# A change to a kernel

A Trainium2 kernel in raw Bass. Each change is traced through the code before it is run; then its result is given, and at the end why.

## The inputs

The reference program's inputs, by name, type and shape:

~~~text
x: float32 [2, 1024, 256]
ctx_1024: float32 [2, 64, 256]
mask_Bx1x1xS2_ff0: float32 [2, 1, 1, 64]
L0_attn_fwd_norm: float32 [256]
L0_attn_fwd_inproj: float32 [1024, 256]
L0_attn_fwd_convw: float32 [512, 4]
L0_attn_fwd_convb: float32 [512]
L0_attn_fwd_xproj: float32 [96, 512]
L0_attn_fwd_dtw: float32 [512, 64]
L0_attn_fwd_dtb: float32 [512]
L0_attn_fwd_Alog: float32 [512, 16]
L0_attn_fwd_Dp: float32 [512]
L0_attn_fwd_outproj: float32 [256, 512]
L0_attn_bwd_norm: float32 [256]
L0_attn_bwd_inproj: float32 [1024, 256]
L0_attn_bwd_convw: float32 [512, 4]
L0_attn_bwd_convb: float32 [512]
L0_attn_bwd_xproj: float32 [96, 512]
L0_attn_bwd_dtw: float32 [512, 64]
L0_attn_bwd_dtb: float32 [512]
L0_attn_bwd_Alog: float32 [512, 16]
L0_attn_bwd_Dp: float32 [512]
L0_attn_bwd_outproj: float32 [256, 512]
L0_attn_normf: float32 [256]
L0_xattn_Wq: float32 [256, 256]
L0_xattn_Wk: float32 [256, 256]
L0_xattn_Wv: float32 [256, 256]
L0_xattn_Wo: float32 [256, 256]
L0_ffn_ln1_g: float32 [256]
L0_ffn_ln1_b: float32 [256]
L0_ffn_ln2_g: float32 [256]
L0_ffn_ln2_b: float32 [256]
L0_ffn_w_qkv: float32 [256, 768]
L0_ffn_w_o: float32 [256, 256]
L0_ffn_w_gate: float32 [256, 8]
L0_ffn_w1: float32 [8, 256, 1024]
L0_ffn_b1: float32 [8, 1024]
L0_ffn_w2: float32 [8, 1024, 256]
L0_ffn_b2: float32 [8, 256]
L1_attn_norm_w: float32 [256]
L1_attn_in_proj_w: float32 [1024, 256]
L1_attn_conv_w: float32 [512, 1, 4]
L1_attn_conv_b: float32 [512]
L1_attn_x_proj_w: float32 [48, 512]
L1_attn_dt_proj_w: float32 [512, 16]
L1_attn_dt_proj_b: float32 [512]
L1_attn_A_log: float32 [512, 16]
L1_attn_D: float32 [512]
L1_attn_out_proj_w: float32 [256, 512]
L1_xattn_Wq: float32 [256, 256]
L1_xattn_bq: float32 [256]
L1_xattn_Wk: float32 [256, 256]
L1_xattn_bk: float32 [256]
L1_xattn_Wv: float32 [256, 256]
L1_xattn_bv: float32 [256]
L1_xattn_Wo: float32 [256, 256]
L1_xattn_bo: float32 [256]
L1_ffn_cn_w1: float32 [256, 256]
L1_ffn_cn_b1: float32 [256]
L1_ffn_cn_w2: float32 [256, 128]
L1_ffn_cn_b2: float32 [128]
L1_ffn_cn_w3: float32 [128, 64]
L1_ffn_cn_b3: float32 [64]
L1_ffn_cn_w4: float32 [64, 1]
L1_ffn_cn_b4: float32 [1]
L1_ffn_gc_w1: float32 [256, 128]
L1_ffn_gc_b1: float32 [128]
L1_ffn_gc_w2: float32 [128, 64]
L1_ffn_gc_b2: float32 [64]
L1_ffn_gc_w3: float32 [64, 1]
L1_ffn_gc_b3: float32 [1]
L1_ffn_adaptive_range: float32 [1]
~~~

## The kernel

This version passes the check below. Parts that the changes do not touch are left out, as marked.

~~~python
from contextlib import ExitStack
import concourse.bass as bass
from concourse import mybir
F32 = mybir.dt.float32
BF16 = mybir.dt.bfloat16
ACT = mybir.ActivationFunctionType
ALU = mybir.AluOpType
AX = mybir.AxisListType
P = 128
B, S, D = 2, 1024, 256
T = B * S
KD = D // P
# ... lines 13 to 16 left out
EB = EI // P
NS = 16
TAPS = 4
# ... lines 20 to 31 left out
        self.core, self.stack = core, ExitStack()
# ... lines 33 to 40 left out
        core = self.core
# ... lines 42 to 87 left out
def norm(core, consts, src, dst, center, weight=None, bias=None, add_to=None, prefetch=()):
# ... lines 89 to 180 left out
def mixers(core, consts, xn, res, x, runs, post, source=None):
# ... lines 182 to 186 left out
    with core.scope() as s:
# ... lines 188 to 191 left out
        taps = s.sb("taps", [P, EB * TAPS, P])
# ... lines 193 to 202 left out
        pad = s.sb("pad", [P, EB, CH + TAPS - 1])
# ... lines 204 to 213 left out
        rows_d = core.nc.dram_tensor(f"{first}_rows", (2, 2 * NS, CH), F32, kind="Internal").ap()
# ... lines 215 to 222 left out
        xn_ready, res_ready = s.sem("xn_ready"), s.sem("res_ready")
        work_ready = [s.sem("work_ready0"), s.sem("work_ready1")]
        work_free = [s.sem("work_free0"), s.sem("work_free1")]
        a_ready, x_scaled, z_scaled, front = s.sem("a_ready"), s.sem("x_scaled"), s.sem("z_scaled"), s.sem("front")
        u_ready, gate_ready, soft_step, soft_ready = (s.sem("u_ready"), s.sem("gate_ready"), s.sem("soft_step"),
                                                      s.sem("soft_ready"))
        dt_ready, dx_ready, stored = s.sem("dt_ready"), s.sem("dx_ready"), s.sem("stored")
        row_loaded = [s.sem(f"row_loaded{n}") for n in range(NS // 2)]
        decay_ready, dbu_ready, scanned, kept = (s.sem("decay_ready"), s.sem("dbu_ready"), s.sem("scanned"),
                                                 s.sem("kept"))
        product_ready, product_used, y_read, y_ready = (s.sem("product_ready"), s.sem("product_used"),
                                                        s.sem("y_read"), s.sem("y_ready"))
        product_lent, kept_lent = s.sem("product_lent"), s.sem("kept_lent")
        taps_first_loaded, ln_paired, squares_paired = (s.sem("taps_first_loaded"), s.sem("ln_paired"),
                                                        s.sem("squares_paired"))
        first_x, first_kept, folded, fold_silu = (s.sem("first_x"), s.sem("first_kept"), s.sem("folded"),
                                                  s.sem("fold_silu"))
        soft_abs, half_step, half_ready = s.sem("soft_abs"), s.sem("half_step"), s.sem("half_ready")
        last_gated, last_squared, last_var, last_log, last_rstd, last_scaled = (
            s.sem("last_gated"), s.sem("last_squared"), s.sem("last_var"), s.sem("last_log"), s.sem("last_rstd"),
            s.sem("last_scaled"))
        squared, rstd_ready, normed, x_added = (s.sem("squared"), s.sem("rstd_ready"), s.sem("normed"),
                                                s.sem("x_added"))
        block = s.block()
        tile = {}
# ... lines 248 to 256 stand in the diff
            if g:
                place("out", g - 1, KD)
            if g + 1 < NC:
                place("rows", g + 1, 1)
                place("dt", g + 1, EB)
            if g and g < NC and post is not None:
                place("var", g - 1, 1)
            if g < NC:
                place("gate", g, EB)
            if g + 2 < NC:
                place("x", g + 2, EB)
        def bank(w):
            return psum[:, SCANS + 2 + w % 2, :]
        def at(c):
            return slice(c * CH, (c + 1) * CH)
        def stat(c, var):
            if var:
                return psum[:, SCANS if c == 1 else SCANS + 1, :]
            return psum[:, c % 2, :]
        def first_bank(m):
            return psum[:, SCANS + 2 + m if m < KD else m, :]
        def relu_of(g, e):
            return pad[:, e, 0:CH] if g else dt[:, 1, e, :]
        def tokens(t, k, g):
            r, b, c = CHUNKS[g]
# ... lines 282 to 286 left out
        def _(sp):
            def reload(w, tile_part, key, loaded):
                sp.wait_ge(work_ready[w % 2], w // 2 + 1)
                sp.dma_start(tile_part, key).then_inc(loaded, 16)
            def store_rows(g):
                w = tile["rows", g, 0]
# ... lines 293 to 298 left out
            def load_x(c):
                if source is not None:
                    sp.dma_start(x[:, :, at(c)], dram[source][:, :, at(c)]).then_inc(source_loaded[c], 16)
# ... lines 302 to 304 left out
            for r, run in enumerate(runs):
                sp.dma_start(cols[r][:], dram[f"{run[0]}_cols"]).then_inc(small_loaded, 16)
                sp.dma_start(a_neg[r][:], dram[f"{run[0]}_alog"]).then_inc(small_loaded, 16)
            sp.dma_start(state[:, 0:TAPS * EB], dram[f"{first}_fold"]).then_inc(small_loaded, 16)
            sp.dma_start(taps[:, 0:KD * TAPS, :], dram[f"{first}_taps"][:, 0:KD * TAPS, :]).then_inc(taps_first_loaded, 16)
# ... lines 310 to 314 left out
            sp.dma_start(taps[:, KD * TAPS:, :], dram[f"{first}_taps"][:, KD * TAPS:, :]).then_inc(taps_loaded, 16)
# ... lines 316 to 319 left out
            for g in range(NC):
                if g + 2 < NC and (g + 2) % PER_RUN == 0:
                    name = runs[CHUNKS[g + 2][0]][0]
                    reload(tile["x", g + 1, EB - 1], w_in[:, :, 0:EI], dram[f"{name}_in"][:, :, 0:EI], in_x_loaded)
                    reload(tile["conv", g + 1, EB - 1], taps[:], dram[f"{name}_taps"], taps_loaded)
                    reload(tile["rows", g + 1, 0], w_x[:], dram[f"{name}_x"], x_loaded)
# ... lines 326 to 340 left out
        def _(pe):
            def mean(c):
                if c:
                    pe.wait_ge(ln_paired, c)
                    if c >= 2:
                        pe.wait_ge(ln_centered, c - 1)
                    mm = pe.matmul(stat(c, 0), consts["ones"][:], hc[:, c % 2, :], start=True, stop=True)
                else:
                    if source is not None:
                        pe.wait_ge(source_loaded[0], 16)
                    for k in range(KD):
                        mm = pe.matmul(stat(0, 0), consts["ones"][:], x[:, k, at(0)], start=(k == 0), stop=(k == KD - 1))
                mm.then_inc(ln_mean, 1)
            def variance(c):
                pe.wait_ge(squares_paired, c + 1)
                pe.matmul(stat(c, 1), consts["ones"][:], squares[c % 2][:, 0, :], start=True, stop=True).then_inc(ln_var, 1)
            def late_variance(c, k):
                if k == 0:
                    pe.wait_ge(ln_squared, c + 1)
                    pe.wait_ge(ln_log, 1 if c == 2 else c)
                mm = pe.matmul(stat(c, 1), consts["ones"][:], squares[c % 2][:, k, :], start=(k == 0), stop=(k == KD - 1))
                if k == KD - 1:
                    mm.then_inc(ln_var, 1)
            def first_in_x(m):
                if m == 0:
                    pe.wait_ge(x_scaled, KD)
                    pe.wait_ge(ln_centered, 1)
                for k in range(KD):
                    mm = pe.matmul(first_bank(m), w_in[:, k, m * P:(m + 1) * P], res[:, k, at(0)],
                                   start=(k == 0), stop=(k == KD - 1))
                mm.then_inc(first_x, 1)
            def first_conv(m):
                w = tile["conv", 0, m]
                pe.wait_ge(taps_first_loaded, 16)
                pe.wait_ge(front, 1)
                pe.wait_ge(first_kept, m + 1)
                for j in range(TAPS):
                    mm = pe.matmul(bank(w), taps[:, m * TAPS + j, :], pad[:, m, j:j + CH], start=(j == 0), stop=(j == TAPS - 1))
                mm.then_inc(work_ready[w % 2], 1)
            def first_rows(k, n):
# ... lines 381 to 391 stand in the diff
            def in_x(g, m, k):
                w = tile["x", g, m]
                if k == 0 and m == 0 and g < NCH:
                    pe.wait_ge(xn_ready, g + 1)
                if k == 0:
                    pe.wait_ge(x_scaled, KD * (CHUNKS[g][0] + 1))
                    if w >= 2:
                        pe.wait_ge(work_free[w % 2], w // 2)
                mm = pe.matmul(bank(w), w_in[:, k, m * P:(m + 1) * P], tokens(xn, k, g), start=(k == 0), stop=(k == KD - 1))
                if k == KD - 1:
                    mm.then_inc(work_ready[w % 2], 1)
            def conv(g, m, j):
                w, source = tile["conv", g, m], tile["x", g, m]
                if j == 0:
                    pe.wait_ge(taps_loaded, 16 * (CHUNKS[g][0] + 1))
                    pe.wait_ge(work_free[source % 2], source // 2 + 1)
                    pe.wait_ge(work_free[w % 2], w // 2)
                mm = pe.matmul(bank(w), taps[:, m * TAPS + j, :], pad[:, m, j:j + CH], start=(j == 0), stop=(j == TAPS - 1))
                if j == TAPS - 1:
                    mm.then_inc(work_ready[w % 2], 1)
            def in_z(g, m, k):
                w = tile["gate", g, m]
                if k == 0:
                    pe.wait_ge(z_scaled, KD * (CHUNKS[g][0] + 1))
                    pe.wait_ge(work_free[w % 2], w // 2)
                mm = pe.matmul(bank(w), w_in[:, k, EI + m * P:EI + (m + 1) * P], tokens(xn, k, g),
                               start=(k == 0), stop=(k == KD - 1))
                if k == KD - 1:
                    mm.then_inc(work_ready[w % 2], 1)
            def rows(g, k):
                w = tile["rows", g, 0]
# ... lines 423 to 427 left out
                if k == EB - 1:
                    mm.then_inc(work_ready[w % 2], 1)
            def steps_of(g, m):
                w, source = tile["dt", g, m], tile["rows", g, 0]
                if m == 0:
                    pe.wait_ge(dt_loaded, 16 * (CHUNKS[g][0] + 1))
                    pe.wait_ge(work_free[source % 2], source // 2 + 1)
                pe.wait_ge(work_free[w % 2], w // 2)
                pe.matmul(bank(w), w_dt[:, m * P:(m + 1) * P], xd[0:steps, :], start=True, stop=True)\
                  .then_inc(work_ready[w % 2], 1)
# ... lines 438 to 450 left out
            def out(g, m, k):
# ... lines 452 to 454 left out
                    pe.wait_ge(y_ready, EB * (g + 1))
                    pe.wait_ge(work_free[w % 2], w // 2)
                    if m == 0 and g < NCH:
                        pe.wait_ge(res_ready, KD * (g + 1))
                    pe.matmul(bank(w), consts["ident"][:], tokens(res, m, g), start=True, stop=False)
                mm = pe.matmul(bank(w), w_out[:, k, m * P:(m + 1) * P], dx[:, g % 2, k, :], start=False, stop=(k == EB - 1))
                if k == EB - 1:
                    mm.then_inc(work_ready[w % 2], 1)
            def var(g, k):
                w = tile["var", g, 0]
                if k == 0:
                    pe.wait_ge(squared, g + 1)
                    pe.wait_ge(work_free[w % 2], w // 2)
                mm = pe.matmul(bank(w), consts["ones"][:], square[g % 2][:, k, :], start=(k == 0), stop=(k == KD - 1))
                if k == KD - 1:
                    mm.then_inc(work_ready[w % 2], 1)
            def last_out(m, k):
                w = tile["out", NC - 1, m]
                pe.wait_ge(last_gated, 1) if k == EB - 1 else pe.wait_ge(y_ready, EB * (NC - 1) + k + 1)
                mm = pe.matmul(bank(w), w_out[:, k, m * P:(m + 1) * P], dx[:, (NC - 1) % 2, k, :], start=False, stop=(k == EB - 1))
                if k == EB - 1:
                    mm.then_inc(work_ready[w % 2], 1)
            def last_res(m):
                w = tile["out", NC - 1, m]
                pe.wait_ge(work_free[w % 2], w // 2)
# ... lines 480 to 512 stand in the diff
                        out(g - 1, (i - 16) // EB, i % EB)
                    if g + 1 < NC and 24 <= i < 28:
                        rows(g + 1, i - 24)
                    if g + 1 < NC and i in (30, 31, 34, 35):
                        steps_of(g + 1, (30, 31, 34, 35).index(i))
                    if g and post is not None and 36 <= i < 38:
                        var(g - 1, i - 36)
                    if i in (38, 39) or 42 <= i < 48:
                        in_z(g, (38, 42, 44, 46).index(i - i % KD), i % KD)
                    if g + 2 < NC and 50 <= i < 58:
                        in_x(g + 2, (i - 50) // KD, i % KD)
                    if g == NC - 1 and i in (58, 59):
                        last_res(i - 58)
                    if g == NC - 1 and i in (62, 63):
                        for m in range(KD):
                            last_out(m, i - 62)
            for k in (2, 3):
                for m in range(KD):
                    last_out(m, k)
            if post is not None:
                for m in range(KD):
                    pe.wait_ge(last_squared, m + 1)
                    mm = pe.matmul(psum[:, 0, :], consts["ones"][:], u[:, (NC - 1) % 2, m, :], start=(m == 0), stop=(m == KD - 1))
                mm.then_inc(last_var, 1)
        @block.vector
        def _(dve):
# ... lines 539 to 569 left out
                dve.wait_ge(ln_mean, c + 1)
                dve.tensor_tensor(res[:, :, at(c)], x[:, :, at(c)], stat(c, 0).unsqueeze(1).to_broadcast([P, KD, CH]),
                                  ALU.subtract).then_inc(ln_centered, 1)
            def scale_xn(c):
                dve.wait_ge(rms_rstd_ready, c + 1)
                dve.tensor_tensor(xn[:, :, at(c)], res[:, :, at(c)],
                                  rms_rstd[c % 2].unsqueeze(1).to_broadcast([P, KD, CH]), ALU.mult).then_inc(xn_ready, 1)
            def scale_y(g, m):
                dve.wait_ge(rstd_ready, g + 1)
                dve.scalar_tensor_tensor(out=y[g % 2][:, m, :], in0=y[g % 2][:, m, :], scalar=post[:, m:m + 1], in1=rstd[g % 2],
                                         op0=ALU.mult, op1=ALU.mult).then_inc(normed, 1)
            def scale_first_in(k):
                half = w_in[:, k, 0:EI]
                dve.wait_ge(in_x_loaded, 16)
                dve.tensor_scalar(half, half, runs[0][1][:, k:k + 1], None, ALU.mult).then_inc(x_scaled, 1)
            def keep_first_x(m):
                dve.wait_ge(first_x, m + 1)
                dve.wait_ge(rms_rstd_ready, 1)
                dve.tensor_tensor(pad[:, m, TAPS - 1:TAPS - 1 + CH], first_bank(m), rms_rstd[0], ALU.mult)\
                   .then_inc(first_kept, 1)
            def fold(m, j):
                tap, total_u = state[:, j * EB + m:j * EB + m + 1], u[:, 0, m, :]
                if j == 0:
                    dve.wait_ge(small_loaded, 32 * len(runs) + 16)
                    dve.wait_ge(front, 1)
# ... lines 595 to 601 stand in the diff
                dve.wait_ge(ln_rstd_ready, c + 1)
                dve.tensor_tensor(res[:, :, at(c)], res[:, :, at(c)],
                                  ln_rstd[c % 2].unsqueeze(1).to_broadcast([P, KD, CH]), ALU.mult).then_inc(res_ready, KD)
            def first_relu(m):
                w = tile["dt", 0, m]
                dve.wait_ge(soft_abs, m + 1)
                dve.tensor_scalar(relu_of(0, m), bank(w), cols[0][:, 1, m:m + 1], 0.0, ALU.add, ALU.max)\
                   .then_inc(work_free[w % 2], 1)
            def last_gate():
                e, part = EB - 1, dx[:, (NC - 1) % 2, EB - 1, :]
                dve.wait_ge(gate_ready, NC)
                dve.wait_ge(y_read, NC * EB)
                dve.tensor_tensor(part, part, gate[:, e, :], ALU.mult).then_inc(last_gated, 1)
            def last_scale(m):
                w = tile["out", NC - 1, m]
                dve.wait_ge(last_rstd, 1)
                dve.scalar_tensor_tensor(out=y[(NC - 1) % 2][:, m, :], in0=bank(w), scalar=post[:, m:m + 1],
                                         in1=u[:, (NC - 1) % 2, KD, :], op0=ALU.mult, op1=ALU.mult).then_inc(last_scaled, 1)
            def last_add(m):
                w = tile["out", NC - 1, m]
                if post is not None:
                    dve.wait_ge(last_scaled, m + 1)
                    more = y[(NC - 1) % 2][:, m, :]
                else:
                    dve.wait_ge(work_ready[w % 2], w // 2 + 1)
                    more = bank(w)
                dve.tensor_tensor(tokens(x, m, NC - 1), tokens(x, m, NC - 1), more, ALU.add).then_inc(x_added, 1)
            for k in range(KD):
                scale_first_in(k)
            center(0)
# ... lines 632 to 650 stand in the diff
                dve.wait_ge(work_free[w % 2], w // 2 + 1)
                dve.tensor_tensor(dt[:, 0, e, :], dt[:, 0, e, :], relu_of(0, e), ALU.add).then_inc(dt_ready, 1)
                dve.wait_ge(dt_ready, e + 1)
                dve.tensor_tensor(dx[:, 0, e, :], dt[:, 0, e, :], u[:, 0, e, :], ALU.mult).then_inc(dx_ready, 1)
# ... lines 655 to 662 stand in the diff
                    if i % NS == 3 and unit >= NS:
                        skip(unit // NS - 1)
                    if g and post is not None and i == 46:
                        scale_y(g - 1, 0)
                    if g and post is not None and i == 47:
                        scale_y(g - 1, 1)
            weigh(NC * UNITS - 1)
            skip(NC * EB - 1)
            last_gate()
            if post is not None:
                for m in range(KD):
                    last_scale(m)
            for m in range(KD):
                last_add(m)
        @block.scalar
        def _(act):
            def square_x(c):
                act.wait_ge(ln_centered, c + 1)
                if c >= 2:
                    act.wait_ge(ln_var, c - 1)
                act.activation(squares[c % 2], res[:, :, at(c)], ACT.Square).then_inc(ln_squared, 1)
            def rms_of(c):
                act.wait_ge(ln_var, c + 1)
                if c >= 2:
                    act.wait_ge(xn_ready, c - 1)
                act.activation(rms_rstd[c % 2], stat(c, 1), ACT.Ln, bias=consts["eps"][:, 1:2], scale=1.0 + EPS)\
                   .then_inc(rms_log, 1)
                act.wait_ge(rms_log, c + 1)
                act.activation(rms_rstd[c % 2], rms_rstd[c % 2], ACT.Exp, scale=-0.5).then_inc(rms_rstd_ready, 1)
            def ln_of(c):
                if c >= 2:
                    act.wait_ge(res_ready, KD * (c - 1))
                act.activation(ln_rstd[c % 2], stat(c, 1), ACT.Ln, bias=consts["eps"][:, 0:1]).then_inc(ln_log, 1)
# ... lines 696 to 708 stand in the diff
                w = tile["dt", 0, m]
                act.wait_ge(work_ready[w % 2], w // 2 + 1)
                act.activation(dt[:, 0, m, :], bank(w), ACT.Abs, bias=cols[0][:, 1, m:m + 1]).then_inc(soft_abs, 1)
            def first_relu(m):
                w = tile["dt", 0, m]
                act.activation(relu_of(0, m), bank(w), ACT.Relu, bias=cols[0][:, 1, m:m + 1]).then_inc(work_free[w % 2], 1)
            def first_soft(n):
                half = dt[:, 0, KD * n:KD * n + KD, :]
                act.wait_ge(soft_abs, KD * (n + 1))
                act.activation(half, half, ACT.Exp, scale=-1.0).then_inc(half_step, 1)
                act.wait_ge(half_step, n + 1)
                act.activation(half, half, ACT.Ln, bias=consts["one"][:, 0:1]).then_inc(soft_ready if n else half_ready, 1)
            def store_x(g, m):
                w = tile["x", g, m]
                if m == 0:
                    act.wait_ge(front, g + 1)
                act.wait_ge(work_ready[w % 2], w // 2 + 1)
                act.activation(pad[:, m, TAPS - 1:TAPS - 1 + CH], bank(w), ACT.Copy).then_inc(work_free[w % 2], 1)
            def store_conv(g, m):
                w = tile["conv", g, m]
                if m == 0 and g >= 2:
                    act.wait_ge(y_read, EB * (g - 1))
                act.wait_ge(work_ready[w % 2], w // 2 + 1)
                act.activation(u[:, g % 2, m, :], bank(w), ACT.Identity, bias=cols[CHUNKS[g][0]][:, 0, m:m + 1])\
                   .then_inc(work_free[w % 2], 1)
            def silu_u(g):
                for w in (tile["conv", g, EB - 2], tile["conv", g, EB - 1]):
                    act.wait_ge(work_free[w % 2], w // 2 + 1)
                act.activation(u[:, g % 2, :, :], u[:, g % 2, :, :], ACT.Silu).then_inc(u_ready, 1)
            def store_gate(g, m):
# ... lines 739 to 741 left out
                act.wait_ge(work_ready[w % 2], w // 2 + 1)
# ... lines 743 to 747 left out
            def store_rows(g):
                w = tile["rows", g, 0]
                if g:
                    act.wait_ge(stored, 16 * g)
                act.wait_ge(work_ready[w % 2], w // 2 + 1)
                act.activation(xd[:], bank(w)[0:XD], ACT.Copy).then_inc(work_free[w % 2], 1)
            def store_steps(g, m):
# ... lines 755 to 757 left out
                act.wait_ge(work_ready[w % 2], w // 2 + 1)
# ... lines 759 to 768 left out
            def store_y(g, m):
                for other in (tile["out", g, 0], tile["out", g, 1]):
                    act.wait_ge(work_ready[other % 2], other // 2 + 1)
# ... lines 772 to 777 left out
            def log_var(g):
                w = tile["var", g, 0]
                act.wait_ge(work_ready[w % 2], w // 2 + 1)
# ... lines 781 to 784 left out
                act.activation(rstd[g % 2], rstd[g % 2], ACT.Exp, scale=-0.5).then_inc(rstd_ready, 1)
            def decay(g, i):
                unit = g * UNITS + i
                if i % NS == 0:
                    act.wait_ge(dt_ready, unit // NS + 1)
                if unit >= SCANS and LENT[(unit - SCANS) % UNITS]:
                    act.wait_ge(scanned, unit - SCANS + 1)
                elif unit >= SCANS:
                    last = unit - SCANS
                    act.wait_ge(product_ready, own(last + 1))
                    if CHUNKS[last // UNITS][2] + 1 < BCH:
                        act.activation(state[:, last % UNITS:last % UNITS + 1], psum[:, unit % SCANS, CH - 1:CH], ACT.Copy)\
                           .then_inc(kept, 1)
                        act.wait_ge(kept, (last // UNITS + 1) // 2 * own(UNITS) + own(last % UNITS + 1))
                act.activation(psum[:, unit % SCANS, :], dt[:, g % 2, i // NS, :], ACT.Exp,
                               scale=a_neg[CHUNKS[g][0]][:, i:i + 1]).then_inc(decay_ready, 1)
            act.preload_act_table_set("natural_log_exp_and_others")
            square_x(0)
            square_x(1)
            for c in range(2):
                rms_of(c)
                ln_of(c)
            act.wait_ge(small_loaded, 32 * len(runs) + 16)
            for r in range(len(runs)):
                act.activation(a_neg[r][:], a_neg[r][:], ACT.Exp).then_inc(a_ready, 1)
# ... lines 810 to 838 stand in the diff
                        silu_u(g + 1)
                        act.preload_act_table_set("natural_log_exp_and_others")
                    if g and i in (30, 31):
                        store_y(g - 1, i - 30)
                    if g and post is not None and i == 32:
                        square_y(g - 1)
                    if g + 1 < NC and i == 33:
                        store_rows(g + 1)
                    if g + 1 < NC and i in (36, 37, 40, 41):
                        store_steps(g + 1, (36, 37, 40, 41).index(i))
                    if g + 1 < NC and i == 42:
                        soft_exp(g + 1)
                    if g and post is not None and i == 44:
                        log_var(g - 1)
                    if g + 1 < NC and i == 44:
                        soft_log(g + 1)
                    if g and post is not None and i == 44:
                        exp_var(g - 1)
                    if i in (46, 49, 51, 53):
                        store_gate(g, (46, 49, 51, 53).index(i))
                    if i == 55:
                        silu_gate(g)
                        act.preload_act_table_set("natural_log_exp_and_others")
                    if g + 2 < NC and i in (57, 59, 61, 63):
                        store_x(g + 2, (i - 57) // 2)
            if post is not None:
                tail = u[:, (NC - 1) % 2, :, :]
                for m in range(KD):
                    w = tile["out", NC - 1, m]
                    act.wait_ge(work_ready[w % 2], w // 2 + 1)
                    act.activation(tail[:, m, :], bank(w), ACT.Square).then_inc(last_squared, 1)
                act.wait_ge(last_var, 1)
                act.activation(tail[:, KD, :], psum[:, 0, :], ACT.Ln, bias=consts["eps"][:, 0:1]).then_inc(last_log, 1)
                act.wait_ge(last_log, 1)
                act.activation(tail[:, KD, :], tail[:, KD, :], ACT.Exp, scale=-0.5).then_inc(last_rstd, 1)
        @block.gpsimd
        def _(pool):
            def scale_in(r, z, k):
                half = w_in[:, k, z * EI:(z + 1) * EI]
                pool.wait_ge((in_x_loaded, in_z_loaded)[z], 16 * (r + 1))
                pool.tensor_scalar(half, half, runs[r][1][:, k:k + 1], None, ALU.mult)\
                    .then_inc((x_scaled, z_scaled)[z], 1)
            def scale_res(c):
                pool.wait_ge(xn_ready, c + 1)
                pool.wait_ge(ln_rstd_ready, c + 1)
                for k in range(KD):
                    pool.tensor_tensor(res[:, k, at(c)], res[:, k, at(c)], ln_rstd[c % 2], ALU.mult).then_inc(res_ready, 1)
            def begin_pad(g):
# ... lines 887 to 896 stand in the diff
                    pool.tensor_copy(pad[:, :, 0:TAPS - 1], pad[:, :, CH:CH + TAPS - 1]).then_inc(front, 1)
            def add_relu(g, e):
                pool.wait_ge(soft_ready, g + 1)
                pool.tensor_tensor(dt[:, g % 2, e, :], dt[:, g % 2, e, :], relu_of(g, e), ALU.add).then_inc(dt_ready, 1)
            def times_u(g, e):
                if g >= 2 and e < KD:
                    pool.wait_ge(x_added, KD * (g - 1))
                elif g >= 2 and post is not None:
                    pool.wait_ge(normed, KD * (g - 1))
                elif g >= 2:
                    w = tile["out", g - 2, KD - 1]
                    pool.wait_ge(work_ready[w % 2], w // 2 + 1)
                pool.wait_ge(dt_ready, EB * g + e + 1)
                pool.tensor_tensor(dx[:, g % 2, e, :], dt[:, g % 2, e, :], u[:, g % 2, e, :], ALU.mult).then_inc(dx_ready, 1)
            def times_gate(g, e):
                pool.wait_ge(y_read, EB * g + e + 1)
                pool.wait_ge(gate_ready, g + 1)
                pool.tensor_tensor(dx[:, g % 2, e, :], dx[:, g % 2, e, :], gate[:, e, :], ALU.mult).then_inc(y_ready, 1)
            def add_x(g, m):
                if post is not None:
                    pool.wait_ge(normed, KD * g + m + 1)
                else:
                    w = tile["out", g, m]
                    pool.wait_ge(work_free[w % 2], w // 2 + 1)
                pool.tensor_tensor(tokens(x, m, g), tokens(x, m, g), y[g % 2][:, m, :], ALU.add).then_inc(x_added, 1)
# ... lines 922 to 941 left out
            def pair_x(c):
                if source is not None:
# ... lines 944 to 960 left out
            for g in range(NC):
                for i in range(UNITS):
# ... lines 963 to 975 left out
                    if g + 1 < NC and i in (47, 48, 50, 51):
                        add_relu(g + 1, (47, 48, 50, 51).index(i))
# ... lines 978 to 995 left out
def cross_attention(core, consts, name, x, causal):
    dram = core.dram
    with core.scope() as s:
# ... lines 999 to 1076 left out
        def _(pe):
# ... lines 1078 to 1093 left out
            def mean(c):
                if c < 2:
                    for k in range(KD):
                        mm = pe.matmul(stat_bank(c, 0), consts["ones"][:], x[:, k, at(c)],
                                       start=(k == 0), stop=(k == KD - 1))
                else:
                    if c == 2:
                        pe.wait_ge(log_ready, 2)
                    else:
                        pe.wait_ge(den_log, 2 * (c - 2))
                    pe.wait_ge(x_paired, c - 1)
                    mm = pe.matmul(stat_bank(c, 0), consts["ones"][:], pair[:, 0, :], start=True, stop=True)
                mm.then_inc(mean_ready, 1)
# ... lines 1107 to 1130 left out
            def rows(c, p):
# ... lines 1132 to 1233 left out
            mean(0)
            mean(1)
# ... lines 1236 to 1240 left out
            for c in range(NCH):
                rows(c, 0)
                if c + 1 < NCH:
                    project(c + 1)
                rows(c, 1)
                if c + 2 < NCH:
                    mean(c + 2)
# ... lines 1248 to 1470 left out
def self_attention(core, consts, x, h, res, lns):
    dram = core.dram
    with core.scope() as s:
# ... lines 1474 to 1515 left out
        qk_d = core.nc.dram_tensor("qk_parts", (2, PARTS, H, HD, T), BF16, kind="Internal").ap()
# ... lines 1517 to 1544 left out
        def _(sp):
# ... lines 1546 to 1559 left out
            def load_set(q):
# ... lines 1561 to 1565 left out
                for half in range(2):
                    for r, part in enumerate(QPARTS):
# ... lines 1568 to 1570 left out
                for r, part in enumerate(KPARTS):
# ... lines 1572 to 1594 left out
        def _(pe):
            def mean(c):
                if c >= 2:
                    pe.wait_ge(ln_centered, c - 1)
                for k in range(KD):
                    mm = pe.matmul(banks[:, MEANS[c], :], consts["ones"][:], x[:, k, tok(c)],
                                   start=(k == 0), stop=(k == KD - 1))
                mm.then_inc(ln_mean, 1)
# ... lines 1603 to 1711 left out
            mean(0)
            mean(1)
# ... lines 1714 to 1717 left out
            mean(2)
            mean(3)
# ... lines 1720 to 1738 left out
            for q in range(NSETS):
                for u in range(NU):
                    first, count = before(q, u), before(q, u + 1) - before(q, u)
                    for j in range(HH):
                        weight_tile(q, u, j)
                        for i in range(first + j * count // HH, first + (j + 1) * count // HH):
# ... lines 1745 to 1892 left out
        def _(act):
            def square_x(c):
                act.wait_ge(ln_centered, c + 1)
                if c >= 2:
                    act.wait_ge(ln_var, c - 1)
                act.activation(square[:, c % 2, :, :], res[:, :, tok(c)], ACT.Square).then_inc(ln_squared, 1)
# ... lines 1899 to 1929 left out
            square_x(0)
            square_x(1)
            rstd_of(0)
            rstd_of(1)
            for c in range(NCH):
                for m in range(4):
# ... lines 1936 to 1938 left out
                    if c < 2 and m == 1 + c:
                        square_x(c + 2)
# ... lines 1941 to 2013 left out
NR = NB * NSL // P
XR = 4
def experts(core, consts, h, res, x, routing, loaded):
    dram = core.dram
    with core.scope() as s:
        NT = B * QT
        NP = 2 * NT
        w_gate, b2, before, again, sizes, order, ahead, iota, part = (
            routing[key] for key in ("gate", "b2", "before", "again", "sizes", "order", "ahead", "iota", "part"))
# ... lines 2023 to 2025 left out
        shifted, prob, rank, kept, gate, picked, mask, count = (small[:, n] for n in range(8))
# ... lines 2027 to 2039 left out
        source, empty, shift = s.sb("source", [P, NR]), s.sb("empty", [P, NR]), s.sb("shift", [P, NR])
# ... lines 2041 to 2060 left out
        ht_d = core.nc.dram_tensor("moe_in_rows", (T, D), F32, kind="Internal").ap()
        ys_d = core.nc.dram_tensor("moe_out_rows", (2 * T + NB * NSL, D), F32, kind="Internal").ap()
# ... lines 2063 to 2211 left out
        def _(dve):
# ... lines 2213 to 2243 left out
            running = count.rearrange("p t e -> p (t e)")
# ... lines 2245 to 2282 left out
            link(dve.tensor_copy(source[:], held[:, 1, :]))
            link(dve.scalar_tensor_tensor(out=source[:], in0=held[:, 2, :], scalar=float(P), in1=source[:],
                                          op0=ALU.mult, op1=ALU.add))
            link(dve.tensor_scalar(shift[:], source[:], T - 0.5, -float(T), ALU.is_ge, ALU.mult))
            link(dve.tensor_tensor(shift[:], shift[:], source[:], ALU.add))
# ... lines 2288 to 2290 left out
            link(dve.tensor_tensor(source[:], empty[:], source[:], ALU.add))
            dve.tensor_copy(target[:], source[:]).then_inc(target_ready, 1)
# ... lines 2293 to 2403 left out
def coupling(core, consts, r, x, out):
    dram = core.dram
    CYCLES = 3
    with core.scope() as s:
# ... lines 2408 to 2418 left out
        mean = s.sb("mean", [P, KD, B])
# ... lines 2420 to 2450 left out
        def _(pe):
# ... lines 2452 to 2483 left out
            for q in range(KD):
                mm = pe.matmul(psum[:, 7, 0:B], g1[:, q, :], mean[:, q, :], start=(q == 0), stop=(q == KD - 1))
# ... lines 2486 to 2547 left out
        def _(dve):
            count = [1]
            def link(ins):
                count[0] += 1
                ins.then_inc(step, 1)
                dve.wait_ge(step, count[0])
# ... lines 2554 to 2556 left out
            dve.tensor_reduce(mean[:], r[:].rearrange("p k (b t) -> p k b t", b=B), AX.X, ALU.add).then_inc(step, 1)
# ... lines 2558 to 2583 left out
def rows(a):
    return a.reshape(-1, P, a.shape[-1]).transpose(1, 0, 2)
def mamba_arrays(name, inproj, xproj, dtw, outproj, convw, convb, dtb, skip, alog, rank):
# ... lines 2587 to 2589 left out
    taps = np.zeros((P, EB * TAPS, P), np.float32)
    taps[np.arange(P), :, np.arange(P)] = convw.reshape(EB, P, TAPS).transpose(1, 0, 2).reshape(P, EB * TAPS)
    x[BC0:XD] = xproj[rank:].reshape(2, NS, EI).transpose(1, 0, 2).reshape(2 * NS, EI)
    return {
        f"{name}_in": rows(inproj.T), f"{name}_x": rows(x.T), f"{name}_dt": dtw.T,
        f"{name}_out": rows(outproj.T),
# ... lines 2596 to 2599 left out
def xattn_arrays(name, i, p, transposed, biased):
# ... lines 2601 to 2604 left out
    return {name + "_w": np.stack([rows(m) for m in w], 1), name + "_bias": np.stack([cols(v, KD) for v in (bq, bk, bo)], 1),
            name + "_v_bias": bv[None]}
def layout(i):
    a = {"xT": rows(i["x"].reshape(T, D).T)}
# ... lines 2609 to 2618 left out
    a["ctxT"] = rows(i["ctx_1024"].reshape(B * SK, D).T).reshape(P, KD, B, SK)
# ... lines 2620 to 2622 left out
    a["a0_qk"] = rows(qkv[:, 0:2].reshape(D, 2 * D))
    a["a0_v"] = rows(qkv[:, 2].reshape(D, D))
    a["a0_o"] = rows(i[f + "w_o"])
# ... lines 2626 to 2628 left out
    a["moe_gate"] = rows(i[f + "w_gate"])
    a["moe_w1"] = np.stack([np.concatenate([rows(i[f + "w1"][e]).reshape(P, KD * F), i[f + "b1"][e].reshape(FB, P).T], 1)
                            for e in range(E)])
    a["moe_w2"] = np.stack([rows(i[f + "w2"][e]).reshape(P, FB * D) for e in range(E)])
# ... lines 2633 to 2643 left out
    a["c_w1"], a["c_w2"], a["c_w3"] = rows(i[g + "cn_w1"]), rows(i[g + "cn_w2"]), i[g + "cn_w3"]
# ... lines 2645 to 2647 left out
    a["g_w1"], a["g_w2"] = rows(i[g + "gc_w1"]), i[g + "gc_w2"]
# ... lines 2649 to 2670 left out
        core = Core(nc, ctx, dram)
# ... lines 2672 to 2712 left out
def kernel(**inputs):
# ... lines 2714 to 2718 left out
    dram = {k: nc.dram_tensor(f"in_{k}", v.shape, mybir.dt.from_np(v.dtype), kind="ExternalInput").ap()
            for k, v in arrays.items()}
    out = nc.dram_tensor("out", (P, KD, T), F32, kind="ExternalOutput").ap()
# ... lines 2722 to 2725 left out
~~~

## The check

Each version is built for the chip and then run in the instruction-level simulator with its race detector on. The run must end, and the outputs must be finite and agree with the reference within bounds. A version can fail by a data race, a semaphore race, a deadlock, NaN or inf, wrong values, a read of memory that it has not written, or a refusal by the build. The simulator fills memory that was never written with NaN and refuses most reads of bytes that still belong to an earlier tile.

## Change 1, to the kernel above

~~~diff
--- before.py
+++ after.py
@@ -248,9 +248,14 @@
         def place(kind, g, count):
             for m in range(count):
                 tile[kind, g, m] = len(tile)
-        for kind, count in (("conv", KD), ("rows", 1), ("dt", EB)):
-            place(kind, 0, count)
+        place("conv", 0, 1)
+        place("rows", 0, 1)
+        for m in range(KD):
+            tile["dt", 0, m] = len(tile)
         place("x", 1, EB)
+        for m in range(KD, EB):
+            tile["dt", 0, m] = len(tile)
+        folds = [(m, j) for j in range(TAPS) for m in (1, 2)] + [(3, j) for j in range(TAPS)]
         for g in range(NC + 1):
             if g + 1 < NC:
                 place("conv", g + 1, EB)
@@ -381,11 +386,12 @@
                 w = tile["rows", 0, 0]
                 if n == 0:
                     pe.wait_ge(x_loaded, 16)
-                if k < KD:
-                    source = tile["conv", 0, k]
+                if k == 0:
+                    source = tile["conv", 0, 0]
                     pe.wait_ge(work_free[source % 2], source // 2 + 1)
+                    pe.wait_ge(first_kept, KD)
                 else:
-                    pe.wait_ge(fold_silu, k - KD + 1)
+                    pe.wait_ge(fold_silu, k)
                 mm = pe.matmul(bank(w)[0:XD], w_x[:, k, :], u[:, 0, k, :], start=(n == 0), stop=(n == EB - 1))
                 if n == EB - 1:
                     mm.then_inc(work_ready[w % 2], 1)
@@ -480,33 +486,31 @@
                 pe.wait_ge(res_ready, KD * NCH)
                 pe.matmul(bank(w), consts["ident"][:], tokens(res, m, NC - 1), start=True, stop=False)
             mean(0)
+            mean(1)
             first_in_x(0)
-            mean(1)
-            first_in_x(1)
             variance(0)
-            first_in_x(2)
-            first_in_x(3)
+            for m in range(1, EB):
+                first_in_x(m)
             variance(1)
-            for m in range(KD):
-                first_conv(m)
-            for n, k in enumerate((0, 2, 3, 1)):
-                first_rows(k, n)
+            first_conv(0)
+            for k in range(EB):
+                first_rows(k, k)
             mean(2)
             steps_of(0, 0)
             steps_of(0, 1)
             mean(3)
-            steps_of(0, 2)
-            steps_of(0, 3)
             for m in range(EB):
                 for k in range(KD):
                     in_x(1, m, k)
+            steps_of(0, 2)
+            steps_of(0, 3)
             for g in range(NC):
                 for i in range(UNITS):
                     total(g, i)
-                    if g == 0 and i in (2, 3):
-                        late_variance(2, i - 2)
-                    if g == 0 and i in (8, 9):
-                        late_variance(3, i - 8)
+                    if g == 0 and i in (4, 5):
+                        late_variance(2, i - 4)
+                    if g == 0 and i in (10, 11):
+                        late_variance(3, i - 10)
                     if g + 1 < NC and i < 16:
                         conv(g + 1, i // TAPS, i % TAPS)
                     if g and 16 <= i < 24:
@@ -595,7 +599,7 @@
                     dve.wait_ge(first_kept, m + 1)
                     dve.tensor_scalar(total_u, pad[:, m, 0:CH], tap, None, ALU.mult).then_inc(folded, 1)
                 else:
-                    dve.wait_ge(folded, KD * (j - 1) + m - KD + 1)
+                    dve.wait_ge(folded, folds.index((m, j - 1)) + 1)
                     dve.scalar_tensor_tensor(out=total_u, in0=pad[:, m, j:j + CH], scalar=tap, in1=total_u,
                                              op0=ALU.mult, op1=ALU.add).then_inc(folded, 1)
             def scale_first_res(c):
@@ -632,19 +636,21 @@
             center(1)
             for m in range(KD + 1):
                 keep_first_x(m)
+            fold(1, 0)
             fold(2, 0)
             keep_first_x(3)
-            fold(3, 0)
             for j in range(1, TAPS):
-                for m in (2, 3):
-                    fold(m, j)
+                fold(1, j)
+                fold(2, j)
+            for j in range(TAPS):
+                fold(3, j)
             for c in range(2):
                 scale_xn(c)
                 scale_first_res(c)
             center(2)
+            first_relu(0)
+            first_relu(1)
             center(3)
-            for m in range(KD):
-                first_relu(m)
             for e in range(KD):
                 w = tile["dt", 0, e]
                 dve.wait_ge(half_ready, 1)
@@ -655,8 +661,8 @@
             for g in range(NC):
                 for i in range(UNITS):
                     unit = g * UNITS + i
-                    if g == 0 and i in (14, 20):
-                        scale_xn(2 if i == 14 else 3)
+                    if g == 0 and i in (16, 22):
+                        scale_xn(2 if i == 16 else 3)
                     scan(g, i)
                     if unit and not LENT[(unit - 1) % UNITS]:
                         weigh(unit - 1)
@@ -696,13 +702,13 @@
                 act.wait_ge(ln_log, c + 1)
                 act.activation(ln_rstd[c % 2], ln_rstd[c % 2], ACT.Exp, scale=-0.5).then_inc(ln_rstd_ready, 1)
             def silu_conv(m):
-                if m < KD:
+                if m == 0:
                     w = tile["conv", 0, m]
                     act.wait_ge(work_ready[w % 2], w // 2 + 1)
                     act.activation(u[:, 0, m, :], bank(w), ACT.Silu, bias=cols[0][:, 0, m:m + 1])\
                        .then_inc(work_free[w % 2], 1)
                 else:
-                    act.wait_ge(folded, KD * (TAPS - 1) + m - KD + 1)
+                    act.wait_ge(folded, folds.index((m, TAPS - 1)) + 1)
                     act.activation(u[:, 0, m, :], u[:, 0, m, :], ACT.Silu, bias=cols[0][:, 0, m:m + 1])\
                        .then_inc(fold_silu, 1)
             def first_abs(m):
@@ -810,29 +816,31 @@
             for r in range(len(runs)):
                 act.wait_ge(a_ready, len(runs) + r)
                 act.activation(a_neg[r][:], a_neg[r][:], ACT.Copy, scale=-1.0).then_inc(a_ready, 1)
-            for m in (0, 2, 3, 1):
+            for m in range(EB):
                 silu_conv(m)
             act.preload_act_table_set("natural_log_exp_and_others")
             store_rows(0)
             first_abs(0)
             first_abs(1)
             first_soft(0)
-            for m in (2, 3):
-                first_abs(m)
-                first_relu(m)
-            square_x(2)
             act.wait_ge(a_ready, 2 * len(runs))
             for g in range(NC):
                 for i in range(UNITS):
                     decay(g, i)
-                    if g == 0 and i == 2:
+                    if g == 0 and i < EB:
+                        store_x(1, i)
+                    if g == 0 and i == 3:
+                        square_x(2)
+                    if g == 0 and i in (4, 5):
+                        first_abs(i - 2)
+                        first_relu(i - 2)
+                    if g == 0 and i == 6:
                         first_soft(1)
+                    if g == 0 and i == 7:
                         square_x(3)
-                    if g == 0 and i in (8, 14):
-                        rms_of(2 if i == 8 else 3)
-                        ln_of(2 if i == 8 else 3)
-                    if g == 0 and i in (3, 4, 5, 7):
-                        store_x(1, (3, 4, 5, 7).index(i))
+                    if g == 0 and i in (10, 16):
+                        rms_of(2 if i == 10 else 3)
+                        ln_of(2 if i == 10 else 3)
                     if g + 1 < NC and i in (9, 13, 17, 21):
                         store_conv(g + 1, i // 4 - 2)
                     if g + 1 < NC and i == 22:
@@ -887,10 +895,9 @@
                 if g >= 2:
                     pool.wait_ge(dt_ready, EB * g)
                 elif g:
-                    for m in range(KD):
-                        w = tile["conv", 0, m]
-                        pool.wait_ge(work_ready[w % 2], w // 2 + 1)
-                    pool.wait_ge(folded, KD * TAPS)
+                    w = tile["conv", 0, 0]
+                    pool.wait_ge(work_ready[w % 2], w // 2 + 1)
+                    pool.wait_ge(folded, len(folds))
                 if CHUNKS[g][2] == 0:
                     pool.memset(pad[:, :, 0:TAPS - 1], 0.0).then_inc(front, 1)
                 else:
~~~

### Trace

1. The diff in order.
- Tile table: `("conv",0,0)`=0, `("rows",0,0)`=1, dt 0,1 = 2,3, x(1) = 4..7, dt 2,3 = 8,9, conv(1) from 10; new list `folds`.
- `first_rows`: waits on `work_free`, `first_kept`, `fold_silu`.
- PE prologue: `mean(1)` earlier, one conv, `in_x(1)` before `steps_of(0,2)`; late variances at i=4,5 and 10,11.
- DVE: fold waits and order, `first_relu` before `center(3)`, `scale_xn` at 16 and 22.
- ACT: silu order; `store_x`, `square_x`, `first_abs`, `first_relu`, `first_soft`, `rms_of`/`ln_of` at new indices.
- Pool: `begin_pad(1)` waits.

2. Tile numbering against issue order. PE fills 0 (`first_conv(0)`), 1 (rows), 2, 3, 4..7, 8, 9, then `conv(1)`. Even tiles count on `work_ready[0]` as 1..5 (0,2,4,6,8), odd ones on `work_ready[1]` as 1..5. Issue order equals number order, so each count names one tile. The drains are ACT (0,1), DVE (2,3), ACT (4..9). Can an ACT increment of `work_free[0]` overtake the DVE one? `store_x(1,0)` waits `work_ready[0]`>=3, set by `in_x(1,0)`, which waits `work_free[0]`>=2, the DVE drain of tile 2. The sequence is forced.

3. Banks 6 and 7 hold `first_bank(0)` and `first_bank(1)`. Conv tile 0 uses bank w%2=0 and waits `first_kept`>=1. Rows tile 1 uses the other bank, where `first_conv(1)` formerly waited `first_kept`>=2. Is that wait lost? `pe.wait_ge(first_kept, KD)` now stands in `first_rows` at k=0, and KD=2, so the read of `first_bank(1)` has ended. Closed.

4. Fold sequence. `folds` is (1,0),(2,0),(1,1),(2,1),(1,2),(2,2),(1,3),(2,3),(3,0)..(3,3), twelve entries. DVE issues exactly that, with `keep_first_x(3)` in between, which increments another semaphore. `fold(1,1)` waits 1, `fold(2,3)` waits 6, `fold(3,3)` waits 11: each the previous link of its own chain. `silu_conv(1..3)` waits 7, 8, 12. `fold_silu` then rises 1,2,3 and `first_rows(k)` waits k. u channel 1 is first written by `fold(1,0)`, its taps coming from `state[:, 0:TAPS*EB]`, loaded under `small_loaded`.

5. Pad reuse. `store_x(1,0)` overwrites pad. Remaining readers are `first_conv(0)`, the folds and the copy in `begin_pad(1)` itself. `begin_pad(1)` waits `work_ready[0]`>=1 and `folded`>=12 before incrementing `front`; `store_x` waits `front`>=2. The dropped conv tile has no reader left. Relu values for g=0 live in `dt[:,1]`, so `first_relu(2)` after `store_x` does not touch pad.

6. Prologue progress. `mean(1)` before `first_in_x(0)` needs `ln_paired` 1 and no product of `first_in_x`. `in_x(1,0)` needs `work_free[0]`>=2; DVE `first_relu(0)` needs `soft_abs` 1, from `steps_of(0,0)`, which PE issued earlier. `center(2)` needs `mean(2)`, earlier than both. `center(3)` needs `mean(3)`, issued before `in_x`. No cycle.

7. Loop entry. `decay(0,0)` needs `dt_ready` 1: DVE after `half_ready` and `work_free`>=2. Then `store_x(1,0)` frees tile 4, and `in_x(1,2)` (w=6) waits `work_free[0]`>=3. `steps_of(0,2)` (w=8) waits 4, given at ACT i=2; `steps_of(0,3)` waits `work_free[1]`>=4, given at i=3. Decays 0..3 have no reuse wait if SCANS is 4, as banks 0..3, stats 4,5 and work 6,7 suggest. Decay 4 needs unit 0 weighed; DVE weighs it after `scan(1)`, and nothing printed there needs PE. `first_abs(2)` at i=4 finds tile 8 ready.

8. PE at i=0: `conv(1,0,0)` waits `work_free[0]`>=5, the drain of tile 8 by ACT i=4. ACT there needs product 0 only. At PE i=4, `conv(1,1,0)` waits `work_free[1]`>=5, given at ACT i=5, which needs unit 1. Early product buffers bear this, with `total(0,0)` already issued. `late_variance(2)` at i=4 needs `ln_squared` 3 from ACT i=3. It closes without a cycle.

9. Late statistics. `rms_of(2)` at ACT i=10 needs `ln_var` 3 from PE i=5. `late_variance(3)` needs `ln_log` 3 from ACT i=10 and `square_x(3)` from i=7. `rms_of(3)` at 16 needs PE i=11. DVE at 16 and 22 then finds the values without needing a later scan.

10. Does `total(0,16)`, if it starts the second sum in bank SCANS+1, overwrite statistic 3 before `ln_of(3)` reads it? `decay(0,16)` now precedes the reads. However, `weigh(unit - 1)` follows `scan(g, i)`: product 16 needs `scan(17)`, which needs `decay(17)`, issued after `ln_of(3)`. The Trainium skill gives ACT a strict FIFO queue. If unit 16 is lent, Pool could multiply after scan 16 alone; the table `LENT` and `total` are left out, so this remains possible only.

11. Pool positions. `add_relu(0,2)` waits `soft_ready`, which moves from ACT i=2 to i=6, behind `decay(6)` and so behind unit 2. If Pool asked for it before producing early scan inputs, a cycle would arise. Likewise `scale_res(2)` waits `xn_ready` 3, now at DVE i=16 rather than 14. Those Pool loop lines are left out. The need for channel 2 arises only at unit 32, which leaves room.

12. The operands are legal: ACT and DVE touch PSUM, Pool only SBUF; no shape grows. The riskiest new access is ACT's read of statistic 3 at i=16, closed by `weigh(unit - 1)` for an unlent unit. The remaining doubts, `LENT` and Pool's early positions, rest on unprinted lines. The forecast is a pass, with a hang or a bank race as the residual risk.

Verdict before the run: it passes the check (chance of passing: 66 in 100).

### Result

The version passed the check. It also gave the right result on a Trainium2 chip.

## Why change 1 passed

A near version failed with a data race:

~~~text
PsumBankConflict: PSUM bank conflict (core 0): PE WRITE(s3_psum) and the earlier DVE READ(s3_psum) both use PSUM bank 7, partitions 0-31, and nothing orders them: the earlier instruction is DVE instruction #11 and engine PE is only synchronized with DVE instructions through #10.
Prior Instruction I-2123 : DVE TensorTensor wait:S[s3_rms_rstd_ready]>=1 out=[dt.float32@s3_pad_set+518:[[2060, 128], [1, 512]]] in=[dt.float32@s3_psum_set+3584:[[4096, 128], [1, 512]], dt.float32@s3_gate_set+1024:[[2048, 128], [1, 512]]] op=AluOpType.mult  update:S[s3_first_kept]++1
[cut]
~~~

From that version to this one:

~~~diff
--- before.py
+++ after.py
@@ -390,4 +390,5 @@
                     source = tile["conv", 0, 0]
                     pe.wait_ge(work_free[source % 2], source // 2 + 1)
+                    pe.wait_ge(first_kept, KD)
                 else:
                     pe.wait_ge(fold_silu, k)
~~~

The place that could most easily break is PSUM bank 7. `keep_first_x(1)` on DVE reads `first_bank(1)`, that is `psum[:, SCANS + 2 + 1, :]`, and the rows tile, now number 1, has `bank(1)`, the same bank. `first_conv(0)` waits only `first_kept >= 1`, and the old `first_conv(1)`, which would have waited 2, is gone. The wait on `work_free` of tile 0 says that ACT drained the other bank. It covers nothing of DVE's second read.

What keeps it right is `pe.wait_ge(first_kept, KD)` at k == 0 of `first_rows`. KD is 256 / 128 = 2, and DVE issues `keep_first_x(0)` and then `keep_first_x(1)`, so the count 2 means both reads have ended.

The near version lacks just that line. Its message names I-2123, a DVE multiply that reads psum at 3584 = 7 × 512 and writes pad at 518 = 515 + 3, which is m = 1. PE was synchronised with DVE through #10 only, and the read is #11. The message does not print the PE writer's id; it is likely the first `first_rows` matmul.

The deciding rule is the message's: PE and DVE accesses to one bank and the same partitions need an order. The Trainium skill's PSUM page agrees, and adds that the hardware raises an error and does not stall.

The trace in hindsight. Step 3 decided it: it found the `first_kept >= 2` wait lost with `first_conv(1)`, and closed it with `pe.wait_ge(first_kept, KD)`. The near run confirms the first half, and the pass of this version, which differs by that line alone, confirms the second. Step 12 ranked another access, ACT's read of statistic 3, as the riskiest; the near run shows the danger at bank 7, already closed in step 3.

SCANS = 4, taken as likely in step 7, follows from the message's offset: bank 7 is SCANS + 3. Steps 10 and 11 rested on left-out lines (`LENT`, `total`, the Pool loop). The pass shows no hang and no conflict reported there in the simulator. The chip's right result is a separate run, and neither run prints the orders themselves.

To carry over. When a change removes a block that reused a PSUM bank, list the waits that went with it, and check that the next writer of that bank on the same engine still waits for the bank's last reader on the other engine, not for an earlier one.
